# A change to a kernel

A Trainium2 kernel in raw Bass. Each change is traced through the code before it is run; then its result is given, and at the end why.

## The inputs

From the reference program:

~~~python
kernel_name = 'mk_decoder_preln_d1_seqx_r4_754e92'
~~~

The reference program's inputs, by name, type and shape:

~~~text
x: float32 [8, 512, 256]
ctx_1024: float32 [8, 64, 256]
L0_attn_qkv_w: float32 [768, 256]
L0_attn_qkv_b: float32 [768]
L0_attn_proj_w: float32 [256, 256]
L0_attn_proj_b: float32 [256]
L0_ffn_w_router: float32 [8, 256]
L0_ffn_w1_stack: float32 [8, 256, 256]
L0_ffn_w2_stack: float32 [8, 256, 256]
L0_ffn_ws1: float32 [512, 256]
L0_ffn_ws2: float32 [256, 512]
~~~

## The kernel

This version passes the check below. Parts that the changes do not touch are left out, as marked.

~~~python
from contextlib import ExitStack
import concourse.bass as bass
from concourse import mybir
F32 = mybir.dt.float32
BF16 = mybir.dt.bfloat16
F32R = mybir.dt.float32r
I32 = mybir.dt.int32
ALU = mybir.AluOpType
ACT = mybir.ActivationFunctionType
AX = mybir.AxisListType
B, S, D = 8, 512, 256
H, HD = 16, 16
P = 128
TB = S // P
KD = D // P
GH = 4
NG = H // GH
SLOTS = NG * TB
AHEAD = 7
PARTS_Q = (0, 0, 0, 1, 1, 2)
PARTS_K = (0, 1, 2, 0, 1, 0)
NS = len(PARTS_Q)
KS_ROWS = NS * HD
KM_ROWS = KS_ROWS + 2
SC = 64
E, F = 8, 256
FS = 512
NFS = FS // P
# ... lines 29 to 34 stand in the diff
C_FIRST = TB * E
C_STEPS = C_FIRST + E
C_UPTO = C_STEPS + B * TB
NCONST = C_UPTO + E * E
def decoder_layer(nc, x, ctx_n, ctx_t, wqk_t, bqk, wv_t, bv, wp_t, bp, wr_t, w1_t, w2_t, ws1_t,
                  ws2_t, ident_d, tri_d, const_d, table_d, out):
    scratch = nc.dram_tensor("qk_parts", [2, 3, 4, P, S], BF16).ap()
    x_rows = nc.dram_tensor("x_rows", [E * ROOM, D], F32).ap()
    y_rows = nc.dram_tensor("y_rows", [TILES * P, D], F32).ap()
    x_turned = nc.dram_tensor("x_turned", [B, P, KD, S], F32).ap()
    with ExitStack() as stack:
        def sem(name):
            return stack.enter_context(nc.semaphore(name))
        bank = [stack.enter_context(nc.psum_tensor(f"bank{i}", [P, 512], F32)) for i in range(8)]
        mid, end = bank[3], bank[7]
        NSB = 3
        def sb(name, shape, dt=F32):
            return stack.enter_context(nc.sbuf_tensor(name, shape, dt))
        xs = sb("xs", [P, B * TB, D])
        ident = sb("ident", [P, P])
        tri = sb("tri", [P, 2, P], BF16)
        const = sb("const", [P, NCONST])
        rank = const[:, 0:TB * E].rearrange("p (t e) -> p t e", e=E)
        first = const[:, C_FIRST:C_FIRST + E]
        steps = const[:, C_STEPS:C_STEPS + B * TB]
        upto = const[:, C_UPTO:C_UPTO + E * E].rearrange("p (a b) -> p a b", b=E)
        chosen = sb("chosen", [P, 2, B * TB, E])
        place = sb("place", [P, 2, B * TB])
        weight = sb("weight", [P, 2, B * TB])
        next_row = sb("next_row", [P, E])
        minus_half = sb("minus_half", [P, TB])
        px = sb("px", [P, TB, SC])
        xm = sb("xm", [P, TB])
        xb = sb("xb", [P, TB])
        xsum = sb("xsum", [P, TB])
        xr = sb("xr", [P, TB])
        rt = {n: sb("rt_" + n, [P, TB, E]) for n in
              ("d", "e", "eq1", "s1", "oh1", "e2", "eq2", "s2", "oh2", "row", "p1", "p2")}
        rc = {n: sb("rc_" + n, [P, TB]) for n in ("m", "m1", "sm1", "m2", "sm2", "den", "r")}
        oh = sb("oh", [P, TB, E], BF16)
        rows_i = sb("rows_i", [P, 2, TB], I32)
        zero_i = sb("zero_i", [1, E], I32)
        zeros = sb("zeros", [P, D])
        st = [sb(f"st{i}", [P, TB, 6]) for i in range(2)]
        mv = [sb(f"mv{i}", [P, TB, 2]) for i in range(2)]
        var = [sb(f"var{i}", [P, TB]) for i in range(2)]
        rstd = [sb(f"rstd{i}", [P, TB]) for i in range(2)]
        expert_i = sb("expert_i", [1, TILES], I32)
        row_i = sb("row_i", [1, TILES], I32)
        result_i = sb("result_i", [P, 2, B * TB], I32)
        result_now = sb("result_now", [P, 2, TB], I32)
        tiles = sb("tiles", [P, E])
        incl = sb("incl", [P, E])
        excl = sb("excl", [P, E])
        shift = sb("shift", [P, E])
        counted = sb("counted", [P, E])
        with ExitStack() as phase:
            def sb1(name, shape, dt=F32):
# ... lines 93 to 137 left out
        tab_t = sb("tab_t", [1, TILES])
        tab_a = sb("tab_a", [1, TILES, E])
        tab_b = sb("tab_b", [1, TILES, E])
        tab_c = sb("tab_c", [1, 2, TILES])
        tab_0 = sb("tab_0", [1, TILES])
# ... lines 143 to 219 left out
        def _(sp):
# ... lines 221 to 281 left out
                if prv2:
                    turned_store(b - 2)
                if prv:
                    context_load(b - 1)
                max_rows(b, par, 2)
                max_rows(b, par, 3)
                if nxt2:
                    for c in range(3):
                        scratch_out(b + 2, par, c)
                if nxt:
                    max_rows(b + 1, 1 - par, 0)
                if nxt2:
                    scratch_out(b + 2, par, 3)
            sp.wait_ge(tri_set, 1)
            for i in range(2):
                sp.dma_start(KS[i][KS_ROWS:KM_ROWS], tri[:, 1, :]).then_inc(ones_in, 16)
            for c in range(4):
                scratch_out(0, 0, c)
            stack_load(0, 0)
            for c in range(4):
                scratch_out(1, 1, c)
            max_rows(0, 0, 0)
            batch(0, 0)
            batch(1, 1)
            with sp.Fori(0, 2) as i:
                for u in range(2):
                    batch(2 * i + 2 + u, u)
            sp.wait_ge(q3_done, 4 * B)
            sp.dma_start(wsraw[:, 0, :], ws1_t.rearrange("p k f -> p (k f)")).then_inc(ws_in, 16)
            sp.dma_start(wsraw[:, 1, :], ws2_t.rearrange("p k f -> p (k f)")).then_inc(ws_in, 16)
            batch(6, 0)
            sp.wait_ge(s_ready, 64 * 7)
            sp.dma_start(w1raw[:], w1_t).then_inc(w1_in, 16)
            sp.dma_start(w2raw[:], w2_t).then_inc(w2_in, 16)
            batch(7, 1)
            sp.wait_ge(vmm_done, 2 * B)
            sp.wait_ge(scr_out, 64 * B)
            sp.dma_start(tab_0[:], table_d).then_inc(table_in, 16)
            turned_store(B - 2)
            context_load(B - 1)
            turned_store(B - 1)
            sp.wait_ge(zero_done, 1)
            apart(sp)
            for e in range(E):
                row = sp.value_load(zero_i[0:1, e:e + 1], min_val=0, max_val=E * ROOM - P)
                sp.dma_start(x_rows[bass.ds(row, P), :], zeros[:]).then_inc(zero_out, 16)
            def tile_load(t, i, u):
                if not (isinstance(t, int) and t < RING):
                    sp.wait_ge(tx_done, t - RING + 1)
                    apart(sp)
                row = sp.value_load(row_i[0:1, bass.ds(t, 1)], min_val=0,
                                    max_val=E * ROOM - P)
                sp.dma_start(xt[:, u, :], x_rows[bass.ds(row, P), :]).then_inc(xt_in[u], 16)
            def tile_store(t, i, u):
                sp.wait_ge(yt_done, t + 1)
                apart(sp)
                sp.dma_start(y_rows[bass.ds(P * t, P), :], yt[:, u, :]).then_inc(yt_out[u], 16)
            sp.wait_ge(table_done, 1)
# ... lines 340 to 351 stand in the diff
                sp.dma_start(out[bass.ds(b, 1)].rearrange("o (t p) d -> p (o t) d", p=P),
                             tile(b, 0, TB)).then_inc(out_done, 16)
            def half_load(b, h):
                if not (isinstance(b, int) and b == 0):
                    sp.wait_ge(xsl_done, 2 * b + h - 1)
# ... lines 357 to 369 stand in the diff
            def misc_free(prev):
                if prev:
                    pe.wait_ge(prev[0], prev[1])
            def transposes(a, k, prev):
                pe.wait_ge(norm_done, TB * (a + 1))
                misc_free(prev)
                for t in range(TB):
                    mm = pe.transpose(mid[:, t * P:(t + 1) * P], xn[0][:, t, k * P:(k + 1) * P],
                                      ident[:])
                mm.then_inc(tr_done, 1)
                return xnT_done, KD * a + k + 1
            def project_qk(a, c, prev):
                pe.wait_ge(xnT_done, KD * (a + 1))
                misc_free(prev)
                for k in range(KD):
                    mm = pe.matmul(mid[:], wqk[:, k, c * P:(c + 1) * P], xnT[0][:, k, :],
                                   start=(k == 0), stop=(k == KD - 1))
                mm.then_inc(qkmm_done, 1)
                return qk_done, 4 * a + c + 1
            def project_v(a, i, prev):
                misc_free(prev)
                for t in range(2):
                    for k in range(KD):
                        mm = pe.matmul(mid[:, t * D:(t + 1) * D],
                                       xnT[0][:, k, (2 * i + t) * P:(2 * i + t + 1) * P],
                                       wv[:, k, :], start=(k == 0), stop=(k == KD - 1))
                mm.then_inc(vmm_done, 1)
                return v_done, 4 * a + 2 * i + 2
            def max_scores(a, par, m):
                if m == 0:
                    pe.wait_ge(stack_in, 16 * 2 * NS * (a + 1))
                for q in range(TB):
                    n = 4 * m + q
                    if not (isinstance(a, int) and a == 0 and n < 2):
                        pe.wait_ge(max_done, 64 * a + n - 1)
                    pe.matmul(bank[4 + n % 2][:], QS[par][0:KS_ROWS, m, q * P:(q + 1) * P],
                              KS[par][0:KS_ROWS, m, :], start=True, stop=True
                              ).then_inc(mx_ready, 1)
                    yield
            def turn_max(a, g, prev):
                pe.wait_ge(max_done, 64 * a + 16 * (g + 1))
                misc_free(prev)
                pe.transpose(end[0:GH * TB, 0:P], mneg[:, g % 2, :], ident[:]
                             ).then_inc(tm_done, 1)
                return m2_done, NG * a + g + 1
            def turn_sums(b, g, prev):
                pe.wait_ge(o_done, NG * b + g + 1)
                misc_free(prev)
                for t in range(TB):
                    mm = pe.transpose(end[:, t * P:(t + 1) * P], o_sb[:, t * P:(t + 1) * P],
                                      ident[:])
                mm.then_inc(turn_done, 1)
                return on_done, NG * b + g + 1
            def turn_heads(b, k, prev):
                pe.wait_ge(on_done, NG * (b + 1))
                misc_free(prev)
                for t in range(TB):
# ... lines 427 to 520 left out
            def batch(b, par):
# ... lines 522 to 526 left out
                for s in range(SLOTS):
# ... lines 528 to 533 left out
                    elif nxt:
                        ahead = max_scores(b + 1, 1 - par, m - SLOTS)
                    for j in range(GH):
                        scores(b, par, s, j)
                        next(ahead, None)
                        if j == 1:
                            if s > 0:
                                values(b, par, s - 1)
                            elif prv:
# ... lines 543 to 562 left out
                    if s % 4 == 1:
# ... lines 564 to 566 left out
                        elif nxt:
                            in_end = turn_max(b + 1, 0, in_end)
                    if s % 4 == 2:
                        if s > 2:
                            in_end = turn_sums(b, s // 4 - 1, in_end)
                        elif prv:
# ... lines 573 to 600 left out
            with pe.Fori(0, 2) as i:
# ... lines 602 to 662 left out
                    mm = pe.transpose(bank[4 + u % 2][:, k * P:(k + 1) * P],
                                      sq_t[:, u % 2, k * P:(k + 1) * P], ident[:])
                mm.then_inc(th_done, 1)
            def tile_down(t, u):
                pe.wait_ge(htl_done, t + 1)
                if not (isinstance(t, int) and t < 2):
                    pe.wait_ge(yt_done, t - 1)
                e = tile_expert(u)
                three_passes(bank[6 + u % 2][:, 0:D], [
                    ([hT2[i][:, u % 2, k, :] for i in range(2)],
                     [w2[i][:, bass.ds(e, 1), k, :] for i in range(2)]) for k in range(F // P)
                ]).then_inc(l2_done, 1)
            def tile_step(s, i, u):
                if not (isinstance(s, int) and s + 1 >= TILES):
                    tile_turn(s + 1, i + (u == RING - 1), (u + 1) % RING)
                if not (isinstance(s, int) and s >= TILES):
                    tile_up(s, u)
                if not (isinstance(s, int) and not 1 <= s <= TILES):
                    tile_turn_hidden(s - 1, u + RING - 1)
                if not (isinstance(s, int) and s < 2):
                    tile_down(s - 2, u + RING - 2)
                    if not (isinstance(s, int) and s + RING - 2 >= TILES):
                        load_expert(s + RING - 2, u + RING - 2)
            pe.wait_ge(table_done, 1)
            tile_turn(0, 0, 0)
            for t in range(RING):
                load_expert(t, t)
            pe.wait_ge(w1_hi, 4)
            pe.wait_ge(w1_lo, 4)
            pe.wait_ge(w2_hi, 4)
            pe.wait_ge(w2_lo, 4)
            for s in range(RING):
                tile_step(s, 0, s)
            with pe.Fori(1, TILES // RING - 1) as i:
                for u in range(RING):
                    tile_step(RING * i + u, i, u)
            for s in range(TILES - RING, TILES + 2):
                tile_step(s, s // RING, s % RING)
            def shared_up(b, h):
                pe.wait_ge(xsl_done, 2 * b + h + 1)
                for c in range(NFS):
                    if not (isinstance(b, int) and b == 0 and h == 0):
                        pe.wait_ge(relus_done, NFS * (2 * b + h - 1) + c + 1)
                    three_passes(bank[c][:, 0:HB], [
                        ([ws1[i][:, k, c * P:(c + 1) * P] for i in range(2)],
                         [xs2[i][:, h, k, :] for i in range(2)]) for k in range(KD)
                    ]).then_inc(up_done, 1)
            def shared_down(b, h):
                pe.wait_ge(hsl_done, NFS * (2 * b + h + 1))
                if not (isinstance(b, int) and b == 0):
                    pe.wait_ge(shared_done, 2 * b + h - 1)
                for t in range(2):
                    mm = three_passes(bank[4 + h][:, t * D:(t + 1) * D], [
                        ([hs[i][:, h, c, t * P:(t + 1) * P] for i in range(2)],
                         [ws2[i][:, c, :] for i in range(2)]) for c in range(NFS)])
                mm.then_inc(down_done, 1)
            pe.wait_ge(ws_hi, 2)
# ... lines 720 to 737 stand in the diff
                act.wait_ge(tr_done, KD * a + k + 1)
                if not (isinstance(a, int) and a == 0):
                    act.wait_ge(vmm_done, 2 * a)
                act.activation(xnT[0][:, k, :], mid[:], ACT.Copy).then_inc(xnT_done, 1)
            def copy_qk(a, c):
                act.wait_ge(qkmm_done, 4 * a + c + 1)
                if not (isinstance(a, int) and a == 0 and c < 2):
                    act.wait_ge(r1_done, 4 * a + c - 1)
                act.activation(qk[:, c % 2, :], mid[:], ACT.Identity, bias=bqks[:, c:c + 1]
                               ).then_inc(qk_done, 1)
            def second_part(a, c):
                act.wait_ge(r1_done, 4 * a + c + 1)
                if not (isinstance(a, int) and a == 0):
                    act.wait_ge(scr_out, 64 * a)
                act.activation(parts[:, 1, c, :], rest[:, c % 2, :], ACT.Copy).then_inc(q2_done, 1)
            def copy_o(b, g):
                act.wait_ge(pv_done, SLOTS * b + TB * (g + 1))
                if not (isinstance(b, int) and b == 0 and g == 0):
                    act.wait_ge(turn_done, NG * b + g)
                act.activation(o_sb[:], bank[6][:], ACT.Copy).then_inc(o_done, 1)
            def copy_oT(b, k):
                act.wait_ge(ont_done, KD * b + k + 1)
                if not (isinstance(b, int) and b == 0):
                    act.wait_ge(pj_done, 2 * b)
                act.activation(oT[:, k, :], end[:], ACT.Copy).then_inc(oT_done, 1)
            def copy_front(a, r, k):
                act.wait_ge(f_tr, KD * (2 * a + r) + k + 1)
                if r == 0:
                    if not (isinstance(a, int) and a == 0):
                        act.wait_ge(lg_done, a)
                    dst = xnT[1]
                else:
                    if not (isinstance(a, int) and a == 0):
                        act.wait_ge(rt_mm, a)
                        act.wait_ge(turned_out, 16 * a)
                    dst = xrT
                act.activation(dst[:, k, :], (end, mid)[r][:], ACT.Copy).then_inc(f_T, 1)
            def context_probs(a):
                act.wait_ge(xm_done, 2 * a + 2)
                if not (isinstance(a, int) and a == 0):
                    act.wait_ge(pt_done, a)
                    act.wait_ge(xr_done, a)
                for t in range(TB):
                    act.activation(px[:, t, :], mid[:, t * SC:(t + 1) * SC], ACT.Exp,
                                   bias=xb[:, t:t + 1], scale=D ** -0.5,
                                   accum_out=xsum[:, t:t + 1]).then_inc(px_done, 1)
            def copy_probs(a):
                act.wait_ge(pt_done, a + 1)
                if not (isinstance(a, int) and a == 0):
                    act.wait_ge(xpv_done, 2 * a)
                act.activation(pT[0:SC, :], mid[0:SC, :], ACT.Copy).then_inc(pT_done, 1)
            def router_exp(a):
                act.wait_ge(rt_d, a + 1)
                if not (isinstance(a, int) and a == 0):
                    act.wait_ge(rt_step, ROUTE_STEPS * a)
                act.activation(rt["e"][:], rt["d"][:], ACT.Exp).then_inc(rt_e, 1)
            def batch(b, par):
                prv2, prv, nxt, nxt2 = flags(b)
                for s in range(SLOTS):
# ... lines 797 to 813 left out
                    if s % 4 == 0:
                        if s > 0:
                            copy_o(b, s // 4 - 1)
                        elif prv:
# ... lines 818 to 837 left out
            with act.Fori(0, 2) as i:
# ... lines 839 to 888 left out
                if not (isinstance(t, int) and t < RING):
                    act.wait_ge(yt_out[u % RING], 16 * i)
                act.activation(yt[:, u % RING, :], bank[6 + u % 2][:, 0:D], ACT.Copy
                               ).then_inc(yt_done, 1)
            def tile_step(s, i, u):
                if not (isinstance(s, int) and s + 1 >= TILES):
                    tile_hi(s + 1, u + 1)
                if not (isinstance(s, int) and s >= TILES):
                    tile_relu(s, u)
                if not (isinstance(s, int) and not 1 <= s <= TILES):
                    tile_hidden_hi(s - 1, u + 1)
                if not (isinstance(s, int) and s < 2):
                    tile_result(s - 2, i - (u < 2), (u + RING - 2) % RING)
            act.wait_ge(rows_out, 16 * 2 * TB * B)
            act.wait_ge(turned_out, 16 * B)
            tile_hi(0, 0)
            for s in range(2 * RING):
                tile_step(s, s // RING, s % RING)
            with act.Fori(2, TILES // RING - 1) as i:
                for u in range(RING):
                    tile_step(RING * i + u, i, u)
            for s in range(TILES - RING, TILES + 2):
                tile_step(s, s // RING, s % RING)
            def shared_hi(b, h):
                act.wait_ge(xs3_in[h], 16 * (b + 1))
                if not (isinstance(b, int) and b == 0):
                    act.wait_ge(up_done, NFS * (2 * b + h - 1))
                act.activation(xs2[0][:, h].rearrange("p k s -> p (k s)"),
                               xs3[:, h].rearrange("p k s -> p (k s)"), ACT.Copy
                               ).then_inc(xsh_done, 1)
            def shared_relu(b, h):
                n = NFS * (2 * b + h)
                for c in range(NFS):
                    act.wait_ge(up_done, n + c + 1)
                    if not (isinstance(b, int) and b == 0 and h == 0):
                        act.wait_ge(sqs_done, n - NFS + c + 1)
                    act.activation(relu_s[:, c, :], bank[c][:, 0:HB], ACT.Relu
                                   ).then_inc(relus_done, 1)
            def shared_square(b, h):
                n = NFS * (2 * b + h)
                for c in range(NFS):
                    act.wait_ge(relus_done, n + c + 1)
                    if not (isinstance(b, int) and b == 0 and h == 0):
                        act.wait_ge(hsl_done, n - NFS + c + 1)
                    act.activation(sq_s[:, c, :], relu_s[:, c, :], ACT.Square
                                   ).then_inc(sqs_done, 1)
            def shared_hidden_hi(b, h):
                n = NFS * (2 * b + h)
                if not (isinstance(b, int) and b == 0):
                    act.wait_ge(down_done, 2 * b + h - 1)
                for c in range(NFS):
                    act.wait_ge(sqs_done, n + c + 1)
                    act.activation(hs[0][:, h, c, :], sq_s[:, c, :], ACT.Copy
                                   ).then_inc(hsh_done, 1)
            act.wait_ge(w2_lo, 4)
            act.wait_ge(ws_in, 32)
            act.activation(ws1[0][:].rearrange("p k f -> p (k f)"), wsraw[:, 0, :], ACT.Copy
# ... lines 946 to 971 stand in the diff
                if first:
                    dve.wait_ge(x_in[a], 16)
                if not (isinstance(a, int) and a == 0):
                    dve.wait_ge(mv_done, TB * a)
                apart(dve)
                for t in range(TB):
                    dve.bn_stats(st[0][:, t, :], tile(a, t)[:, 0]).then_inc(bn_done, 1)
                    yield
                if not (isinstance(a, int) and a == 0):
                    dve.wait_ge(norm_done, TB * a)
                dve.wait_ge(bn_done, TB * (a + 1))
                apart(dve)
                for t in range(TB):
                    dve.bn_aggr(mv[0][:, t, :], st[0][:, t, :]).then_inc(mv_done, 1)
                yield
                dve.wait_ge(mv_done, TB * (a + 1))
                if not (isinstance(a, int) and a == 0):
                    dve.wait_ge(rstd_done, a)
                dve.tensor_scalar(var[0][:], mv[0][:, :, 1], EPS, None, ALU.add).then_inc(var_done, 1)
            def norm(a):
                dve.wait_ge(rstd_done, a + 1)
                if not (isinstance(a, int) and a == 0):
                    dve.wait_ge(tr_done, KD * a)
                for t in range(TB):
                    dve.tensor_scalar(xn[0][:, t, :], tile(a, t)[:, 0], mv[0][:, t, 0:1],
                                      rstd[0][:, t:t + 1], ALU.subtract, ALU.mult
                                      ).then_inc(norm_done, 1)
                    yield
            def first_part(a, c):
                dve.wait_ge(qk_done, 4 * a + c + 1)
                if not (isinstance(a, int) and a == 0):
                    dve.wait_ge(scr_out, 64 * a)
                apart(dve)
                dve.tensor_copy(parts[:, 0, c, :], qk[:, c % 2, :]).then_inc(q1_done, 1)
            def copy_v(a, par, i):
                dve.wait_ge(vmm_done, 2 * a + i + 1)
                if i == 0 and not (isinstance(a, int) and a < 2):
                    dve.wait_ge(pv_done, SLOTS * (a - 1))
                for t in range(2):
                    dve.tensor_tensor(
                        VO[par][:, 2 * i + t, :, 1:1 + HD],
                        mid[:, t * D:(t + 1) * D].rearrange("p (h d) -> p h d", d=HD),
                        bvs[:].rearrange("p (h d) -> p h d", d=HD), ALU.add
                    ).then_inc(v_done, 1)
            def maxima(a, m):
                g = m // GH
                for q in range(TB):
                    n = 4 * m + q
                    dve.wait_ge(mx_ready, 64 * a + n + 1)
                    if m % GH == 0 and q == 0 and not (isinstance(a, int) and a == 0 and g < 2):
                        dve.wait_ge(tm_done, NG * a + g - 1)
                    dve.tensor_reduce(mneg[:, g % 2, m % GH * TB + q:m % GH * TB + q + 1],
                                      bank[4 + n % 2][:], AX.X, ALU.max, negate=True
                                      ).then_inc(max_done, 1)
                    yield q
            def split_max(a, g):
                G = NG * a + g
# ... lines 1029 to 1216 left out
            def batch(b, par):
                prv2, prv, nxt, nxt2 = flags(b)
                routing = iter(())
                for s in range(SLOTS):
# ... lines 1221 to 1246 left out
                    elif nxt:
# ... lines 1248 to 1257 left out
                    elif s != 5:
# ... lines 1259 to 1263 left out
                    if s % 4 == 1:
                        if s // 4 + 1 < NG:
                            split_max(b, s // 4 + 1)
                        elif nxt:
                            split_max(b + 1, 0)
                    if s % 4 == 2:
                        if s > 2:
                            normalise(b, s // 4 - 1)
                        elif prv:
# ... lines 1273 to 1311 left out
            with dve.Fori(0, 2) as i:
# ... lines 1313 to 1367 left out
            step(dve.tensor_tensor(tab_a[:], tab_t[:].unsqueeze(2).to_broadcast([1, TILES, E]),
                                   incl[0:1, :].unsqueeze(1).to_broadcast([1, TILES, E]),
# ... lines 1370 to 1374 left out
            step(dve.tensor_tensor(tab_b[:], tab_a[:],
                                   fin_c[0:1, 0, 0:E].unsqueeze(1).to_broadcast([1, TILES, E]),
# ... lines 1377 to 1403 left out
            def tile_step(s, u):
                if not (isinstance(s, int) and s + 1 >= TILES):
                    tile_lo(s + 1, u + 1)
                if not (isinstance(s, int) and s >= TILES):
# ... lines 1408 to 1416 left out
                                       shift[:].unsqueeze(1).to_broadcast([P, B * TB, E]),
                                       ALU.mult))
                step(dve.tensor_reduce(fin_c[:, i], fin_a[:], AX.X, ALU.add))
            step(dve.tensor_tensor(result_i[:], place[:], fin_c[:], ALU.subtract))
            dve.tensor_copy(result_now[:], result_i[:, :, 0:TB]).then_inc(now_done, 1)
            with dve.Fori(1, TILES // RING - 1) as i:
                for u in range(RING):
                    tile_step(RING * i + u, u)
            for s in range(TILES - RING, TILES + 1):
                tile_step(s, s % RING)
            def shared_lo(b, h):
                dve.wait_ge(xsh_done, 2 * b + h + 1)
                if not (isinstance(b, int) and b == 0):
                    dve.wait_ge(up_done, NFS * (2 * b + h - 1))
                dve.tensor_tensor(xs2[1][:, h].rearrange("p k s -> p (k s)"),
                                  xs3[:, h].rearrange("p k s -> p (k s)"),
                                  xs2[0][:, h].rearrange("p k s -> p (k s)").bitcast(F32),
                                  ALU.subtract).then_inc(xsl_done, 1)
            def shared_hidden_lo(b, h):
                n = NFS * (2 * b + h)
                if not (isinstance(b, int) and b == 0):
                    dve.wait_ge(down_done, 2 * b + h - 1)
                for c in range(NFS):
                    dve.wait_ge(hsh_done, n + c + 1)
                    dve.tensor_tensor(hs[1][:, h, c, :], sq_s[:, c, :],
                                      hs[0][:, h, c, :].bitcast(F32), ALU.subtract
                                      ).then_inc(hsl_done, 1)
            def shared_add(b, h):
                dve.wait_ge(down_done, 2 * b + h + 1)
                x2 = tile(b, 2 * h, 2)
                dve.tensor_tensor(x2, bank[4 + h][:].rearrange("p (t d) -> p t d", t=2), x2,
                                  ALU.add).then_inc(shared_done, 1)
            def experts_add(b, h):
                dve.wait_ge(shared_done, 2 * b + h + 1)
                for t in (2 * h, 2 * h + 1):
                    dve.wait_ge(got_in[t], 32 * (b + 1))
                    x1 = tile(b, t)[:, 0]
                    dve.scalar_tensor_tensor(
                        out=x1, in0=got[:, t, 0, :],
                        scalar=weight[:, 0, bass.ds(b * TB + t, 1)],
                        in1=x1, op0=ALU.mult, op1=ALU.add).then_inc(add1_done, 1)
                for t in (2 * h, 2 * h + 1):
                    dve.wait_ge(add1_done, TB * b + t + 1)
                    x1 = tile(b, t)[:, 0]
                    dve.scalar_tensor_tensor(
                        out=x1, in0=got[:, t, 1, :],
                        scalar=weight[:, 1, bass.ds(b * TB + t, 1)],
                        in1=x1, op0=ALU.mult, op1=ALU.add).then_inc(add2_done, 1)
            def next_results(b):
                for t in range(TB):
                    dve.wait_ge(got_in[t], 32 * b)
                apart(dve)
                dve.tensor_copy(result_now[:], result_i[:, :, bass.ds(b * TB, TB)]
                                ).then_inc(now_done, 1)
            for i in range(2):
                dve.wait_ge(ws_hi, i + 1)
                (ws, raw) = ((ws1, wsraw[:, 0, :]), (ws2, wsraw[:, 1, :]))[i]
# ... lines 1474 to 1496 stand in the diff
        @block.gpsimd
        def _(pool):
            def inverse_std(a):
                pool.wait_ge(var_done, a + 1)
                if not (isinstance(a, int) and a == 0):
                    pool.wait_ge(norm_done, TB * a)
                pool.tensor_tensor(rstd[0][:], var[0][:], minus_half[:], ALU.pow
                                   ).then_inc(rstd_done, 1)
            def add_bias(a):
                pool.wait_ge(norm_done, TB * (a + 1))
                apart(pool)
                for t in range(TB):
                    xt = tile(a, t)[:, 0]
                    pool.tensor_tensor(xt, xt, bps[:], ALU.add).then_inc(xb_done, 1)
            def first_rest(a, c):
                pool.wait_ge(q1_done, 4 * a + c + 1)
                if not (isinstance(a, int) and a == 0 and c < 2):
                    pool.wait_ge(q3_done, 4 * a + c - 1)
                    pool.wait_ge(q2_done, 4 * a + c - 1)
                pool.tensor_tensor(rest[:, c % 2, :], qk[:, c % 2, :], parts[:, 0, c, :],
                                   ALU.subtract).then_inc(r1_done, 1)
            def third_part(a, c):
                pool.wait_ge(q2_done, 4 * a + c + 1)
                pool.tensor_tensor(parts[:, 2, c, :], rest[:, c % 2, :], parts[:, 1, c, :],
                                   ALU.subtract).then_inc(q3_done, 1)
            def row_inverse_std(a, r):
                n = 2 * a + r
                pool.wait_ge(f_var, n + 1)
                if not (isinstance(a, int) and a == 0 and r == 0):
                    pool.wait_ge(f_norm, TB * n)
                pool.tensor_tensor(rstd[1][:], var[1][:], minus_half[:], ALU.pow
                                   ).then_inc(f_rstd, 1)
            def scatter_rows(a, tiles=range(TB)):
                if tiles[0] == 0:
                    pool.wait_ge(rows_done, a + 1)
                    apart(pool)
                for t in tiles:
                    for i in range(2):
                        pool.indirect_dma_start(
                            x_rows, bass.IndirectOffsetOnAxis(ap=rows_i[:, i, t:t + 1], axis=0),
                            normed(a, 1)[:, t, :], None).then_inc(rows_out, 16)
            def batch(b, par):
                prv2, prv, nxt, nxt2 = flags(b)
                for s in range(SLOTS):
                    if prv2 and s == 0:
                        row_inverse_std(b - 2, 1)
                    if nxt2 and s == 2:
                        inverse_std(b + 2)
                    if nxt2 and s == 4:
                        add_bias(b + 2)
                    if prv and s == 9:
                        row_inverse_std(b - 1, 0)
                    if nxt2 and 10 <= s < 14:
                        first_rest(b + 2, s - 10)
                    if nxt2 and 11 <= s < 15:
                        third_part(b + 2, s - 11)
                    if prv2 and s >= 12:
# ... lines 1554 to 1569 left out
            with pool.Fori(0, 2) as i:
# ... lines 1571 to 1591 left out
            for u in range(RING):
                pool.wait_ge(yt_out[u], 16 * (TILES // RING))
            fetch_results(0)
            with pool.Fori(1, B) as b:
                fetch_results(b)
def kernel(x, ctx_1024, L0_attn_qkv_w, L0_attn_qkv_b, L0_attn_proj_w, L0_attn_proj_b,
# ... lines 1598 to 1618 left out
    ins = {
# ... lines 1620 to 1628 left out
        "table": np.arange(TILES, dtype=np.float32)[None],
# ... lines 1630 to 1637 left out
~~~

## The check

Each version is built for the chip and then run in the instruction-level simulator with its race detector on. The run must end, and the outputs must be finite and agree with the reference within bounds. A version can fail by a data race, a semaphore race, a deadlock, NaN or inf, wrong values, a read of memory that it has not written, or a refusal by the build. The simulator fills memory that was never written with NaN and refuses most reads of bytes that still belong to an earlier tile.

## Change 1, to the kernel above

~~~diff
--- before.py
+++ after.py
@@ -29,6 +29,7 @@
 ROOM = B * S + P
 TILES = B * S * 2 // P + E
 RING = 4
+LAG = 2
 ROUTE_STEPS = 18
 HB = S // 2
 EPS = 1e-5
@@ -340,12 +341,16 @@
             sp.wait_ge(zero_out, 16 * E)
             for t in range(RING):
                 tile_load(t, 0, t)
-            with sp.Fori(0, TILES // RING - 1) as i:
+            for t in range(RING, 2 * RING):
+                tile_load(t, 1, t - RING)
+                if t - RING >= LAG:
+                    tile_store(t - RING - LAG, 0, t - RING - LAG)
+            with sp.Fori(1, TILES // RING - 1) as i:
                 for u in range(RING):
                     tile_load(RING * i + u + RING, i + 1, u)
-                    tile_store(RING * i + u, i, u)
-            for u in range(RING):
-                tile_store(TILES - RING + u, TILES // RING - 1, u)
+                    tile_store(RING * i + u - LAG, i, (u - LAG) % RING)
+            for t in range(TILES - RING - LAG, TILES):
+                tile_store(t, t // RING, t % RING)
             def block_out(b):
                 sp.wait_ge(add2_done, TB * (b + 1))
                 apart(sp)
@@ -357,13 +362,15 @@
                     apart(sp)
                 src = x_turned[bass.ds(b, 1)].rearrange("o p k s -> p (o k) s")
                 sp.dma_start(xs3[:, h], src[:, :, h * HB:(h + 1) * HB]).then_inc(xs3_in[h], 16)
-            for h in range(2):
-                half_load(0, h)
-            with sp.Fori(0, B - 1) as b:
+            for b in range(2):
                 for h in range(2):
-                    half_load(b + 1, h)
+                    half_load(b, h)
+            with sp.Fori(0, B - 2) as b:
+                for h in range(2):
+                    half_load(b + 2, h)
                 block_out(b)
-            block_out(B - 1)
+            for b in range(B - 2, B):
+                block_out(b)
             sp.wait_ge(out_done, 16 * B)
         @block.tensor
         def _(pe):
@@ -720,18 +727,17 @@
             pe.wait_ge(ws_lo, 2)
             pe.wait_ge(yt_done, TILES)
             pe.wait_ge(htl_done, TILES)
-            shared_up(0, 0)
-            shared_up(0, 1)
-            shared_down(0, 0)
+            for h in range(2):
+                shared_up(0, h)
             def shared_block(b):
-                shared_up(b, 0)
-                shared_down(b - 1, 1)
-                shared_up(b, 1)
-                shared_down(b, 0)
+                for h in range(2):
+                    shared_up(b, h)
+                    shared_down(b - 1, h)
             shared_block(1)
             with pe.Fori(2, B) as b:
                 shared_block(b)
-            shared_down(B - 1, 1)
+            for h in range(2):
+                shared_down(B - 1, h)
         @block.scalar
         def _(act):
             def copy_xT(a, k):
@@ -946,26 +952,20 @@
                            ).then_inc(ws_hi, 1)
             act.activation(ws2[0][:].rearrange("p k f -> p (k f)"), wsraw[:, 1, :], ACT.Copy
                            ).then_inc(ws_hi, 1)
-            for h in range(2):
-                shared_hi(0, h)
-            shared_relu(0, 0)
-            shared_square(0, 0)
-            shared_hidden_hi(0, 0)
-            def shared_block(b):
-                shared_relu(b - 1, 1)
-                shared_hi(b, 0)
-                shared_square(b - 1, 1)
-                shared_hidden_hi(b - 1, 1)
-                shared_relu(b, 0)
-                shared_hi(b, 1)
-                shared_square(b, 0)
-                shared_hidden_hi(b, 0)
-            shared_block(1)
-            with act.Fori(2, B) as b:
+            shared_hi(0, 0)
+            def shared_block(b, more=True):
+                for h in range(2):
+                    shared_relu(b, h)
+                    if h == 0:
+                        shared_hi(b, 1)
+                    elif more:
+                        shared_hi(b + 1, 0)
+                    shared_square(b, h)
+                    shared_hidden_hi(b, h)
+            shared_block(0)
+            with act.Fori(1, B - 1) as b:
                 shared_block(b)
-            shared_relu(B - 1, 1)
-            shared_square(B - 1, 1)
-            shared_hidden_hi(B - 1, 1)
+            shared_block(B - 1, False)
         @block.vector
         def _(dve):
             def stats(a, first):
@@ -1474,23 +1474,24 @@
                 dve.tensor_tensor(ws[1][:].rearrange("p k f -> p (k f)"), raw,
                                   ws[0][:].rearrange("p k f -> p (k f)").bitcast(F32),
                                   ALU.subtract).then_inc(ws_lo, 1)
-            for h in range(2):
-                shared_lo(0, h)
-            shared_hidden_lo(0, 0)
-            def shared_block(b):
-                shared_lo(b, 0)
-                shared_hidden_lo(b - 1, 1)
-                shared_add(b - 1, 0)
-                experts_add(b - 1, 0)
-                shared_lo(b, 1)
-                shared_hidden_lo(b, 0)
-                shared_add(b - 1, 1)
-                experts_add(b - 1, 1)
-                next_results(b)
+            shared_lo(0, 0)
+            def shared_block(b, more=True):
+                for h in range(2):
+                    if h == 0:
+                        shared_lo(b, 1)
+                    elif more:
+                        shared_lo(b + 1, 0)
+                    if not (isinstance(b, int) and b == 0):
+                        shared_add(b - 1, h)
+                        experts_add(b - 1, h)
+                        if h == 1:
+                            next_results(b)
+                    shared_hidden_lo(b, h)
+            shared_block(0)
             shared_block(1)
-            with dve.Fori(2, B) as b:
+            with dve.Fori(2, B - 1) as b:
                 shared_block(b)
-            shared_hidden_lo(B - 1, 1)
+            shared_block(B - 1, False)
             for h in range(2):
                 shared_add(B - 1, h)
                 experts_add(B - 1, h)
~~~

### Trace

1. Hunks in order.
   - Constant: `LAG = 2`.
   - SP expert phase: `tile_store` trails `tile_load` by two more tiles. Touches `xt`, `yt`, `y_rows`, `tx_done`, `yt_done`, `xt_in[u]`, `yt_out[u]`.
   - SP shared phase: `half_load` runs two blocks ahead of `block_out`. Touches `xs3`, `xs3_in`, `xsl_done`, `add2_done`, `out_done`.
   - PE: `shared_down(b-1,h)` now follows `shared_up(b,h)`. Banks 0-3 (up), 4 and 5 (down).
   - ACT: relu, next hi, square, hidden_hi per half. Touches `xs2[0]`, `relu_s`, `sq_s`, `hs[0]`.
   - DVE: next lo, add, experts_add, next_results, hidden_lo per half. Touches `xs2[1]`, `hs[1]`, `xs`, `result_now`.

2. Expert indices. TILES = 8*512*2/128+8 = 72, so TILES//RING = 18. Head: loads 0-3, then 4, 5, 6 with store 0, 7 with store 1. Loop i=1..16: i=1 gives load 8 with store 2 in slot (0-2)%4=2, load 9 with store 3 in slot 3, load 10 with store 4 in slot 0, load 11 with store 5 in slot 1. i=8, u=0: load 36, store 30, slot 2 (30%4=2). i=16, u=3: load 71, store 65, slot 1. Tail: `range(TILES - RING - LAG, TILES)` gives 66..71. Every tile is stored once from slot t%4. The `i` argument of `tile_store` is not read in its body.

3. Does later storing block the ring? ACT overwrites `yt` after `act.wait_ge(yt_out[u % RING], 16 * i)`, so result(t) needs store(t-4). SP issues load n, then store n-6. Load n waits `tx_done` for n-3, the turn of tile n-4, which PE does in step n-5. ACT in the neighbouring steps has reached about result(n-8), needing store n-12, which SP issued long before. Store n-6 waits for result(n-6), in ACT step n-4. That step starts with hi of tile n-3, and load n-3 is already issued. First trips: store 0 comes after load 6, which needs the turn of tile 2; result(4), in ACT step 6, is the first user of store 0. No cycle.

4. DMA semaphores here. Load t+4 waits for `tx_done` t+1, so load t has landed and been used; one load per `xt_in[u]` is in flight. Store t+4 follows `yt_done` t+5, and result(t+4) waited for store t in full. The Trainium skill's DMA page warns that two DMAs in flight on one semaphore can satisfy a wait early; that does not arise. The total per `yt_out[u]` is still 18 stores, as `pool.wait_ge(yt_out[u], 16 * (TILES // RING))` expects.

5. New address form: `bass.ds(P * t, P)` with t = 4i+u-2 has a negative constant for u<2, but i starts at 1, so t≥2 and rows start at 256 or more. The old DVE code already formed `(b-1) * TB + t` in a `bass.ds` with a loop variable. The range is within 72*128 rows.

6. SP shared phase. Head loads (0,0),(0,1),(1,0),(1,1). Load (1,0) waits `xsl_done` 1, lo(0,0); load (1,1) waits 2, lo(0,1). Each is the previous reader of the same `xs3[:, h]`. The ACT reader is covered because lo waits `xsh_done`. Loop b=0..5: load (b+2,1) waits 2b+4, which is lo(b+1,1). Then `block_out(b)`. Last b=5 loads block 7; blocks 6 and 7 are stored after. There are eight outputs, matching `16 * B`.

7. Can SP sit on `block_out(b)` while someone needs load b+3? `block_out(0)` waits `add2_done` 4, made by experts_add(0,1) in DVE block 1, half 1. Before it DVE runs lo(1,1) and lo(2,0), whose loads are issued before `block_out(0)`. Load (3,0) is needed only by hi(3,0) in ACT block 2. In the other direction, load (2,1) waits lo(1,1), placed before add(0,0). Both directions advance.

8. Counter order. PE ups: (0,0),(0,1),(1,0)...(7,1); downs (0,0)...(7,1) in rising order, the last two in the tail. ACT hi: (0,0), then (0,1),(1,0)...(7,0) from block 6, (7,1) from block 7. Loops are ACT 1..6 and DVE 2..6, with 7 unrolled and `more=False`. DVE lo matches hi; hidden_lo runs (0,0)...(7,1); adds run (0,0)...(6,1), then the tail for 7; `next_results` runs for b=1..7. Each threshold of the form 2b+h still names its intended event.

9. First trip across engines. hi(0,0) → xsh 1; lo(0,0) → xsl 1; up(0,0) → up 4; relu(0,0) → relus 4; hi(0,1) → xsh 2; lo(0,1) → xsl 2; up(0,1) waits relus 1..4 → up 8. square and hidden_hi(0,0) → hsh 4; hidden_lo(0,0) → hsl 4. relu(0,1) waits sqs 1..4 → relus 8. hi(1,0) waits up 4 and `xs3_in[0]` 32, both available → xsh 3; lo(1,0) → xsl 3. square(0,1) waits hsl 1..4, met. hidden_hi(0,1) → hsh 8; hidden_lo(0,1) → hsl 8.

10. Block 1. PE up(1,0) → 12, then down(0,0) on hsl 4 → down 1. ACT relu(1,0), hi(1,1) with up 8 → xsh 4. DVE lo(1,1) → xsl 4, add(0,0) on down 1, experts_add(0,0), hidden_lo(1,0), which waits down 1 and hsh 12. ACT hidden_hi(1,0) waits down 1, met. PE up(1,1) on xsl 4, then down(0,1) on hsl 8 → down 2. ACT relu(1,1), hi(2,0) on up 12 → xsh 5. DVE lo(2,0), add(0,1) on down 2, experts, next_results(1), hidden_lo(1,1). Does square(1,1), which waits hsl 12, close a loop? hidden_lo(1,0) precedes lo(2,0) in DVE and relies on down(0,0), which PE issues before up(1,1). It does not.

11. Middle b=4 and last b=7. up(4,0) waits xsl 9, lo(4,0), made in DVE block 3, and relus 29..32, relu(3,1). down(3,0) waits hsl 28 and `shared_done` 5, add(2,0), done in DVE block 3. In block 7, lo(7,1) waits xsh 16, hi(7,1), after relu(7,0). PE's tail down(7,0) waits hsl 60 and shared 13, add(6,0), issued ahead of hidden_lo(7,0). down(7,1) waits hsl 64 and shared 14. Final adds wait down 15 and 16. All met.

12. Overwrites. `xs2[0][:,h]` and `xs2[1][:,h]` are rewritten after up(b-1,h): `NFS * (2 * b + h - 1)`. Bank c is rewritten after its relu. Banks 4+h are rewritten after add(b-1,h), so the PSUM page's rule on two engines in one bank is kept. `hs[:, h]` is rewritten after down(b-1,h). `sq_s` is rewritten after hidden_lo: `n - NFS + c + 1`, which also follows the ACT read, since hidden_lo waits `hsh_done`. The first down now comes even later after the expert phase, under the same `htl_done` and `yt_done` waits.

13. DVE read-after-write: `experts_add` waits `shared_done` and then `add1_done`, so the Vector page's stale-read warning is met. `next_results(b)` still follows experts_add(b-1,1) and waits `got_in` 32*b. The body of `fetch_results` is left out; no added DVE wait ahead of `next_results` depends on gather b.

14. Weighing. No changed index, count or order yields a fault. The riskiest new accesses are the two-ahead `xs3` reload, closed by `sp.wait_ge(xsl_done, 2 * b + h - 1)`, and the delayed `yt` store, closed by `act.wait_ge(yt_out[u % RING], 16 * i)`. What remains is builder behaviour and omitted lines. The forecast is a pass.

Verdict before the run: it passes the check (chance of passing: 90 in 100).

### Result

The version passed the check.

## Why change 1 passed

A near version deadlocked:

~~~text
DeadlockException: Deadlock detected!
simulate(): machine quiescent with 5 timeline(s) still parked — deadlock:
  Core 0: DVE waits for ACT, ACT waits for SP, SP waits for DVE.
  The program has branches, so an instruction said to be still to come may never run.
  Core 0: DVE is stuck at I-11862 (EventSemaphore, just before kernel.py:1429): xsh_done (Sem213) is 4 and must be >= 5. ACT I-8293 (Activation, kernel.py:920) adds 1 on each pass of its loop, and ACT is stuck in that loop at I-12975; 2 more instructions would add to it.
[cut]
~~~

From that version to this one:

~~~diff
--- before.py
+++ after.py
@@ -363,11 +363,13 @@
                 src = x_turned[bass.ds(b, 1)].rearrange("o p k s -> p (o k) s")
                 sp.dma_start(xs3[:, h], src[:, :, h * HB:(h + 1) * HB]).then_inc(xs3_in[h], 16)
-            for h in range(2):
-                half_load(0, h)
-            with sp.Fori(0, B - 1) as b:
+            for b in range(2):
                 for h in range(2):
-                    half_load(b + 1, h)
+                    half_load(b, h)
+            with sp.Fori(0, B - 2) as b:
+                for h in range(2):
+                    half_load(b + 2, h)
                 block_out(b)
-            block_out(B - 1)
+            for b in range(B - 2, B):
+                block_out(b)
             sp.wait_ge(out_done, 16 * B)
         @block.tensor
~~~

The new DVE block runs `shared_lo(b + 1, 0)` before `experts_add(b - 1, 1)`, so SP must have issued the half-0 load of block b+1 before it waits for block b-1's result.

In the near version SP's first loop pass issues `half_load(1, h)` and then `block_out(0)`, which waits `add2_done` 4. The last of those increments comes from `experts_add(0, 1)`, in DVE block 1 behind `shared_lo(2, 0)`. That waits `xsh_done` 5, from ACT's `shared_hi(2, 0)`, which waits `xs3_in[0]` 48. The third load of that half stands behind `block_out(0)` on SP. The message shows this cycle: "DVE waits for ACT, ACT waits for SP, SP waits for DVE", with `xsh_done` 4 and needed 5. The part of the message printed here does not name the SP instruction, but the printed code leads to `block_out(0)`.

Here `half_load(b + 2, h)` precedes `block_out(b)`. Block 2's loads need `xsl_done` 3 and 4, made by `shared_lo(1, 0)` and `shared_lo(1, 1)`, both ahead of the blocking point. The rule comes from the code: each queue waits in order, so the load must precede the wait that depends on it. The reload remains safe through `sp.wait_ge(xsl_done, 2 * b + h - 1)`. The outcome on a chip was not run.

The trace in hindsight. The forecast was right, and step 7 decided it: it places the loads for `lo(2,0)` before `block_out(0)` and checks the opposite wait. Step 6's thresholds recount correctly.

Step 7 has one slip, "needed only by hi(3,0)": `shared_lo(3, 0)` in DVE block 2 also reads `xs3[:, 0]`, though it waits for that hi through `xsh_done` 7, so the conclusion stands.

Step 3 places ACT only at "about result(n-8)", an estimate. Step 13 leans on the left-out body of `fetch_results`. The pass settles in the simulator the doubts about the expert ring, the negative offset in `bass.ds` and the gathers; chip behaviour was not run.

To carry over. When a consumer's next-block stage is moved ahead of the work that releases a store, check that the loading queue issues that next block's loads before it waits for that store's result, and that the earlier loads' buffer-free waits are met by then.
